# A change to a kernel

A Trainium2 kernel in Tile for eight cores. Each change is traced through the code before it is run; then its result is given, and at the end why.

## The inputs

From the reference program:

~~~python
kernel_name = 'mk_decoder_postln_d1_seqx_r4_13d3c4'
~~~

The reference program's inputs, by name, type and shape, before any split over the cores:

~~~text
x: bfloat16 [4, 1024, 256]
ctx_1024: bfloat16 [4, 154, 256]
L0_attn_A_log: bfloat16 [64]
L0_attn_B: bfloat16 [64, 256]
L0_attn_C: bfloat16 [256, 64]
L0_attn_D: bfloat16 [256]
L0_attn_delta: bfloat16 [256]
L0_attn_gamma: bfloat16 [256]
L0_attn_beta: bfloat16 [256]
L0_attn_freq_align: bfloat16 [256]
L0_attn_reward: bfloat16 [256]
L0_xattn_Wq: bfloat16 [256, 256]
L0_xattn_Wkv: bfloat16 [256, 512]
L0_xattn_Wout: bfloat16 [256, 256]
L0_xattn_bout: bfloat16 [256]
L0_ffn_w1_w: bfloat16 [1024, 256]
L0_ffn_w1_s: bfloat16 [1024]
L0_ffn_w2_w: bfloat16 [1024, 256]
L0_ffn_w2_s: bfloat16 [1024]
L0_ffn_h1_w: bfloat16 [1024, 1024]
L0_ffn_h1_s: bfloat16 [1024]
L0_ffn_h2_w: bfloat16 [1024, 1024]
L0_ffn_h2_s: bfloat16 [1024]
L0_ffn_w3_w: bfloat16 [256, 1024]
L0_ffn_w3_s: bfloat16 [256]
~~~

## The kernel

This version passes the check below. Parts that the changes do not touch are left out, as marked.

~~~python
import numpy as np
import ml_dtypes
import concourse.tile as tile
from concourse import bass, mybir
from concourse.kernels.custom_comms.mesh import (
    tile_mesh_allgather_device,
    tile_mesh_alltoall_device,
)
ACT = mybir.ActivationFunctionType
ALU = mybir.AluOpType
F32 = mybir.dt.float32
BF = mybir.dt.bfloat16
ALL = ("core_a", "core_b", "hbm")
GROUPS = [list(range(8))]
P = 128
EPS = 1e-5
SAFE = 240.0
def input_shard_spec():
    return {
        "ctx_1024": (("core_a", "core_b"), None, None),
        "L0_attn_C": (ALL, None),
        "L0_attn_D": (ALL,),
# ... lines 23 to 30 left out
def kernel(tc, ins, outs):
# ... lines 32 to 42 left out
    mask_d = nc.inline_tensor(mask_np.astype(bf16), "mask_c")
    qtk_np = np.stack([256 * np.arange(4)[None, :] + 2 * k + r for r in range(2)], 1).astype(np.float32)
    qtk_d = nc.inline_tensor(qtk_np, "qtk_c")
    hm_d = nc.inline_tensor((k // 16 == np.arange(6)[None, :]).astype(np.float32), "hm_c")
    hmk_np = np.stack(
        [(6 * g + k // 16 == np.arange(16)[None, :]) & (k < (96, 96, 64)[g]) for g in range(3)], 1
    ).astype(np.float32)
    hmk_d = nc.inline_tensor(hmk_np.astype(bf16), "hmk_c")
    from contextlib import ExitStack
    with ExitStack() as st:
        cp = st.enter_context(tc.sbuf_pool(name="const", bufs=1))
        wp = st.enter_context(tc.sbuf_pool(name="work", bufs=4))
        ps = st.enter_context(tc.psum_pool(name="ps", bufs=2))
        ssm = ExitStack()
        sp_ = ssm.enter_context(tc.sbuf_pool(name="ssm", bufs=1))
        alog = cp.tile([64, 1], BF, name="alog")
        nc.sync.dma_start(out=alog[:], in_=ins["L0_attn_A_log"][:].unsqueeze(1))
        dl0 = cp.tile([64, 1], BF, name="dl0")
        nc.scalar.dma_start(out=dl0[:], in_=ins["L0_attn_delta"][0:1].partition_broadcast(64))
        u = sp_.tile([P, 4, 8, 32], BF, name="u")
        va = cp.tile([P, 9, 16, 17], BF, name="va")
        vr = cp.tile([P, 4, 4, 17], BF, name="vr")
        cxT = cp.tile([P, 2, 160], BF, name="cxT")
        lb = [cp.tile([P, 2, 2, 256], BF, name=f"lb{i}") for i in range(2)]
        xv = x[:, :, bass.ds(pid * 32, 32)].rearrange("b (c p) d -> p (b c) d", p=P)
        uv = u[:].rearrange("p b c d -> p (b c) d")
        nc.sync.dma_start(out=uv[:, 0:16], in_=xv[:, 0:16])
        nc.gpsimd.dma_start(out=uv[:, 16:32], in_=xv[:, 16:32])
        ctn = cp.tile([32, 65], BF, name="ctn")
        nc.scalar.dma_start(out=ctn[:, 0:64], in_=ins["L0_attn_C"][:, :])
        nc.sync.dma_start(out=ctn[:, 64:65], in_=ins["L0_attn_D"][:].unsqueeze(1))
        fq = cp.tile([32, 1], BF, name="fq")
        nc.scalar.dma_start(out=fq[:], in_=ins["L0_attn_freq_align"][:].unsqueeze(1))
        rw = cp.tile([1, 32], BF, name="rw")
        nc.sync.dma_start(out=rw[:], in_=ins["L0_attn_reward"][:].unsqueeze(0))
        wtmp = cp.tile([1, 1], F32, name="wtmp")
        nc.vector.memset(wtmp[:], 0.0)
        nc.scalar.activation(out=wtmp[:], in_=wtmp[:], func=ACT.Exp)
        expo = sp_.tile([64, 256], F32, name="expo")
        nc.gpsimd.iota(expo[:, 0:128], [[-1, 128]], base=127, channel_multiplier=0, allow_small_or_imprecise_dtypes=True)
        nc.gpsimd.iota(expo[:, 128:256], [[1, 128]], base=1, channel_multiplier=0, allow_small_or_imprecise_dtypes=True)
        ident = cp.tile([P, P], BF, name="ident")
        nc.gpsimd.memset(ident[:], 1.0)
        nc.gpsimd.affine_select(
            out=ident[:], in_=ident[:], pattern=[[-1, P]], compare_op=ALU.is_equal, fill=0.0, base=0, channel_multiplier=1
        )
        rt = sp_.tile([65, 256], BF, name="rt")
        nc.vector.memset(rt[:], 0.0)
        nc.vector.memset(rt[64:65, 127:128], 1.0)
        e0 = sp_.tile([1, P], BF, name="e0")
        nc.vector.memset(e0[:], 0.0)
        nc.vector.memset(e0[:, 0:1], 1.0)
        rrow = sp_.tile([1, 2, 4, 8, 16], BF, name="rrow")
        nc.vector.memset(rrow[:], 0.0)
        hc = sp_.tile([64, 4, 8, 32], BF, name="hc")
        nc.vector.memset(hc[:], 0.0)
        RG = [96, 96, 64]
        wkp = cp.tile([P, 2, 3, P], BF, name="wkp")
        wqp = cp.tile([P, 2, 3, P], BF, name="wqp")
        kbias = cp.tile([P, 3], F32, name="kbias")
        nc.vector.memset(wkp[:], 0.0)
        nc.vector.memset(wqp[:], 0.0)
        nc.vector.memset(kbias[:], 0.0)
        nc.vector.memset(kbias[96:97, :], 1.0)
        nc.vector.memset(cxT[:], 0.0)
        nc.vector.memset(va[:, :, :, 16:17], 1.0)
        nc.vector.memset(vr[:], 0.0)
        for z_ in lb:
            nc.vector.memset(z_[:, :, :, 0:64], 0.0)
        gam = cp.tile([P, 256], BF, name="gam")
        nc.scalar.dma_start(out=gam[:], in_=ins["L0_attn_gamma"][:].partition_broadcast(P))
        bet = cp.tile([P, 256], BF, name="bet")
        nc.sync.dma_start(out=bet[:], in_=ins["L0_attn_beta"][:].partition_broadcast(P))
        xb = cp.tile([P, 8, 256], BF, name="xb")
        nc.sync.dma_start(
            out=xb[:],
            in_=x[bass.ds(bidx, 1), :, :].rearrange("o (c p) d -> p (o c) d", p=P),
        )
        w1n = cp.tile([P, 256], BF, name="w1n")
        nc.sync.dma_start(out=w1n[:], in_=ins["L0_ffn_w1_w"][:, :])
        w2n = cp.tile([P, 256], BF, name="w2n")
        nc.sync.dma_start(out=w2n[:], in_=ins["L0_ffn_w2_w"][:, :])
        h1n = cp.tile([P, 8, P], BF, name="h1n")
        nc.sync.dma_start(out=h1n[:], in_=ins["L0_ffn_h1_w"].rearrange("(o p) i -> p o i", p=P))
        h2n = cp.tile([P, 8, P], BF, name="h2n")
        nc.sync.dma_start(out=h2n[:], in_=ins["L0_ffn_h2_w"].rearrange("(o p) i -> p o i", p=P))
        w3n = cp.tile([P, 2, P], BF, name="w3n")
        nc.sync.dma_start(out=w3n[:], in_=ins["L0_ffn_w3_w"].rearrange("(o p) i -> p o i", p=P))
        s3 = cp.tile([P, 256], BF, name="s3")
        nc.sync.dma_start(out=s3[:], in_=ins["L0_ffn_w3_s"][:].partition_broadcast(P))
        wkv = cp.tile([P, 2, 512], BF, name="wkv")
        nc.sync.dma_start(out=wkv[:], in_=ins["L0_xattn_Wkv"].rearrange("(k p) o -> p k o", p=P))
        wq = cp.tile([P, 2, 256], BF, name="wq")
        nc.sync.dma_start(out=wq[:], in_=ins["L0_xattn_Wq"].rearrange("(k p) o -> p k o", p=P))
        cx = cp.tile([P, 2, 256], BF, name="cx")
        nc.sync.dma_start(out=cx[:, 0, :], in_=ctx[0, 0:128, :])
        nc.sync.dma_start(out=cx[0:26, 1, :], in_=ctx[0, 128:154, :])
        qtk = cp.tile([P, 4], F32, name="qtk")
        nc.gpsimd.dma_start(out=qtk[:], in_=qtk_d[:, bass.ds(par, 1), :].rearrange("k o t -> k (o t)"))
        hmk = cp.tile([P, 3, 16], BF, name="hmk")
        nc.gpsimd.dma_start(out=hmk[:], in_=hmk_d[:])
        hm = cp.tile([P, 6], F32, name="hm")
        nc.gpsimd.dma_start(out=hm[:], in_=hm_d[:])
        mask = cp.tile([P, 64], BF, name="mask")
        nc.sync.dma_start(out=mask[:], in_=mask_d[:, bass.ds(par, 1), :].rearrange("k o t -> k (o t)"))
        wo = cp.tile([P, 2, 256], BF, name="wo")
        nc.sync.dma_start(out=wo[:], in_=ins["L0_xattn_Wout"].rearrange("(k p) o -> p k o", p=P))
        bo = cp.tile([1, 256], BF, name="bo")
        nc.sync.dma_start(out=bo[:], in_=ins["L0_xattn_bout"][:].unsqueeze(0))
        sc = {}
        for nm in ("w1_s", "w2_s", "h1_s", "h2_s"):
            s = cp.tile([P, 8], BF, name="s" + nm)
            nc.sync.dma_start(out=s[:], in_=ins["L0_ffn_" + nm].rearrange("(o p) -> p o", p=P))
            sc[nm] = s
        la = cp.tile([64, 1], F32, name="la")
        nc.scalar.activation(out=la[:], in_=alog[:], func=ACT.Exp)
        nc.vector.scalar_tensor_tensor(out=la[:], in0=la[:], scalar=-1.0, in1=dl0[:], op0=ALU.mult, op1=ALU.mult)
        nc.scalar.activation(out=rt[0:64, 0:128], in_=expo[:, 0:128], func=ACT.Exp, scale=la[:, 0:1])
        wt = sp_.tile([64, P], BF, name="wt")
        a128 = cp.tile([64, 1], F32, name="a128")
        nc.scalar.activation(out=a128[:], in_=la[:], func=ACT.Exp, scale=128.0)
        nc.scalar.activation(out=wt[:], in_=expo[:, 128:256], func=ACT.Exp, scale=la[:, 0:1])
        nc.vector.tensor_scalar(out=ctn[:], in0=ctn[:], scalar1=fq[:, 0:1], scalar2=None, op0=ALU.mult)
        cps = ps.tile([65, 32], BF, name="cps", tag="mm")
        nc.tensor.transpose(cps[:], ctn[:], ident[0:32, 0:32])
        ctf = cp.tile([65, 32], BF, name="ctf")
        nc.vector.tensor_copy(out=ctf[:], in_=cps[:])
        vps = ps.tile([P, 64], BF, name="vps", tag="mm")
        nc.tensor.transpose(vps[:], rt[0:64, 0:128], ident[0:64, 0:64])
        vw = sp_.tile([P, 64], BF, name="vw")
        nc.vector.tensor_copy(out=vw[:], in_=vps[:])
        sps = ps.tile([64, 2, 512], F32, name="sps", tag="S")
        for h in range(2):
            nc.tensor.matmul(
                sps[:, h, :], vw[:], u[:, 2 * h : 2 * h + 2, :, :].rearrange("p b c d -> p (b c d)"),
                start=True, stop=True,
            )
        for b in range(4):
            nc.gpsimd.tensor_copy(out=rrow[:, :, b, 0, :], in_=rw[:].rearrange("o (h d) -> o h d", h=2))
        tt = sp_.tile([P, 32, P], BF, name="tt")
        for g in range(8):
            tp = ps.tile([P, 16, 32], F32, name="tp", tag=("mm", "pv")[g % 2])
            for i in range(16):
                p = g * 16 + i
                nc.tensor.matmul(tp[:, i, :], rt[:, 127 - p : 255 - p], ctf[:], start=True, stop=True)
            dst = tt[:, :, g * 16 : g * 16 + 16].rearrange("q d p -> q p d")
            if g in (2, 4, 6):
                nc.vector.tensor_copy(out=dst, in_=tp[:])
            else:
                nc.scalar.copy(out=dst, in_=tp[:])
        hst = sp_.tile([64, 8, 4, 32], F32, name="hst")
        sv = sps[:].rearrange("n h (b c d) -> n (h b) c d", b=2, c=8)
        for c in range(1, 8):
            if c == 1:
                nc.vector.tensor_copy(out=hst[:, c], in_=sv[:, :, 0, :])
            else:
                nc.vector.scalar_tensor_tensor(
                    out=hst[:, c], in0=hst[:, c - 1], scalar=a128[:, 0:1],
                    in1=sv[:, :, c - 1, :], op0=ALU.mult, op1=ALU.add,
                )
            hci = nc.gpsimd.tensor_tensor(
                out=hc[:, :, c, :], in0=hst[:, c], in1=ctf[0:64].unsqueeze(1).to_broadcast([64, 4, 32]), op=ALU.mult
            )
        snd = sp_.tile([P, 8, 8, 32], BF, name="snd")
        sw = snd[:].rearrange("p (b r) c d -> p r b c d", r=2)
        for dh in range(2):
            yps = ps.tile([P, 32, 16], F32, name="yps", tag="S")
            nc.tensor.matmul(
                yps[:].rearrange("p c d -> p (c d)"), e0[:],
                rrow[:, dh].rearrange("o b c d -> o (b c d)"), start=True, stop=True,
            )
            for d in range(16):
                nc.tensor.matmul(
                    yps[:, :, d], tt[:, dh * 16 + d, :],
                    u[:, :, :, dh * 16 + d].rearrange("p b c -> p (b c)"),
                    start=False, stop=True, skip_group_check=True,
                )
            nc.tensor.matmul(
                yps[:], wt[:],
                hc[:, :, :, dh * 16 : dh * 16 + 16].rearrange("n b c d -> n (b c) d"),
                start=False, stop=True, skip_group_check=True,
            )
            yv = yps[:].rearrange("p (b c) d -> p b c d", c=8)
            nc.vector.tensor_copy(out=sw[:, 0, :, :, dh * 16 : dh * 16 + 16], in_=yv)
            nc.scalar.copy(out=sw[:, 1, :, :, dh * 16 : dh * 16 + 16], in_=yv)
        with tc.issue_after(hci.ins):
            for wp_, w_ in ((wkp, wkv), (wqp, wq)):
                for g in range(3):
                    nc.gpsimd.tensor_copy(out=wp_[:, :, g, 0 : RG[g]], in_=w_[:, :, 96 * g : 96 * g + RG[g]])
            for i in range(4):
                xc = xb[:, 2 * i : 2 * i + 2, :]
                nc.gpsimd.tensor_tensor(out=xc, in0=xc, in1=bet[:].unsqueeze(1).to_broadcast([P, 2, 256]), op=ALU.add)
        rcv = cp.tile([P, 8, 8, 32], BF, name="rcv")
        tile_mesh_alltoall_device(
            tc, rcv[:].rearrange("p r c d -> p r (c d)"), snd[:].rearrange("p r c d -> p r (c d)"),
            replica_groups=GROUPS,
        )
        ssm.close()
        fp = st.enter_context(tc.sbuf_pool(name="ffn", bufs=2))
        wTa = cp.tile([P, 512], BF, name="wTa")
        wTb = cp.tile([P, 1024], BF, name="wTb")
        wTc = cp.tile([P, 1280], BF, name="wTc")
        tp = ps.tile([P, 4, P], BF, name="wtp", tag="mm")
        for i in range(4):
            nc.tensor.transpose(tp[:, i, :], (w1n, w2n)[i // 2][:, (i % 2) * P : (i % 2) * P + P], ident[:])
        nc.vector.tensor_copy(out=wTa[:], in_=tp[:].rearrange("p a b -> p (a b)"))
        for src, dst in ((h1n, wTb), (h2n, wTc)):
            tp = ps.tile([P, 8, P], BF, name="wtp", tag="mm")
            for i in range(8):
                nc.tensor.transpose(tp[:, i, :], src[:, i, :], ident[:])
            nc.vector.tensor_copy(out=dst[:, 0:1024], in_=tp[:].rearrange("p a b -> p (a b)"))
        tp = ps.tile([P, 2, P], BF, name="wtp", tag="mm")
        for i in range(2):
            nc.tensor.transpose(tp[:, i, :], w3n[:, i, :], ident[:])
        nc.vector.tensor_tensor(out=wTc[:, 1024:1280], in0=tp[:].rearrange("p a b -> p (a b)"), in1=s3[:], op=ALU.mult)
        wAa = cp.tile([P, 8, 512], BF, name="wAa")
        wAb = cp.tile([P, 8, 1024], BF, name="wAb")
        wAc = cp.tile([P, 8, 1280], BF, name="wAc")
        for src, dst in ((wTa, wAa), (wTb, wAb), (wTc, wAc)):
            tile_mesh_allgather_device(tc, dst[:], src[:], "R p f -> S p R f", replica_groups=GROUPS)
        def w_lhsT(nm, kb, o):
            if nm == "w1_w":
                return wAa[:, o, kb * P : kb * P + P]
            if nm == "w2_w":
                return wAa[:, o, 256 + kb * P : 256 + kb * P + P]
            return (wAb if nm == "h1_w" else wAc)[:, kb, o * P : o * P + P]
        s1h = cp.tile([P, 8], F32, name="s1h")
        nc.gpsimd.tensor_scalar(out=s1h[:], in0=sc["w1_s"][:], scalar1=0.5, scalar2=None, op0=ALU.mult)
        s12 = cp.tile([P, 8], F32, name="s12")
        nc.gpsimd.tensor_tensor(out=s12[:], in0=s1h[:], in1=sc["w2_s"][:], op=ALU.mult)
        for nm in ("h1_s", "h2_s"):
            sf = cp.tile([P, 8], F32, name="f" + nm)
            nc.gpsimd.tensor_copy(out=sf[:], in_=sc[nm][:])
            sc[nm] = sf
        nhalf = cp.tile([P, 8], F32, name="nhalf")
        nc.gpsimd.memset(nhalf[:], -0.5)
        ones1 = cp.tile([1, P], BF, name="ones1")
        nc.gpsimd.memset(ones1[:], 1.0)
        zrow = cp.tile([1, 512], BF, name="zrow")
        nc.gpsimd.memset(zrow[:], 0.0)
        def ln_stats(src_list, n, name):
            mv = wp.tile([P, n, 2], F32, name="mv" + name, tag="mv")
            for i, s in enumerate(src_list):
                stt = wp.tile([P, 6], F32, name="st", tag="st")
                nc.vector.bn_stats(out=stt[:], in_=s)
                nc.vector.bn_aggr(out=mv[:, i, :], in_=stt[:])
            rs = wp.tile([P, n], F32, name="rs" + name, tag="rs")
            nc.vector.tensor_scalar(out=rs[:], in0=mv[:, :, 1], scalar1=EPS, scalar2=None, op0=ALU.add)
            nc.gpsimd.tensor_tensor(out=rs[:], in0=rs[:], in1=nhalf[:, 0:n], op=ALU.pow)
            return mv, rs
        def neg_mr(mv, rs, n):
            nm_ = wp.tile([P, n], F32, name="nmr", tag="nmr")
            nc.vector.scalar_tensor_tensor(
                out=nm_[:], in0=mv[:, :, 0], scalar=-1.0, in1=rs[:], op0=ALU.mult, op1=ALU.mult
            )
            return nm_
        kT = cp.tile([P, 3, 1184], BF, name="kT")
        qT = cp.tile([P, 3, 512], BF, name="qT")
        qm = cp.tile([P, 16, 512], BF, name="qm")
        kx = cp.tile([P, 3, 2], F32, name="kx")
        qx = cp.tile([P, 3, 2], F32, name="qx")
        tp = ps.tile([P, 2, 160], BF, name="ctp", tag="mm")
        for kb in range(2):
            nc.tensor.transpose(tp[:, kb, 0:128], cx[:, 0, kb * P : kb * P + P], ident[:])
            nc.tensor.transpose(tp[:, kb, 128:154], cx[0:26, 1, kb * P : kb * P + P], ident[0:26, 0:26])
        nc.scalar.copy(out=cxT[:, :, 0:154], in_=tp[:, :, 0:154])
        for g in range(3):
            pc = ps.tile([P, 160], F32, name="pc", tag="mm")
# ... lines 311 to 313 left out
        pv0 = ps.tile([P, 256], F32, name="pv0", tag="mm")
        for kb in range(2):
            nc.tensor.matmul(pv0[:], cxT[:, kb, 0:128], wkv[:, kb, 256:512], start=kb == 0, stop=kb == 1)
        nc.scalar.copy(out=va[:, 8, :, 0:16], in_=pv0[:].rearrange("p (h d) -> p h d", h=16))
        prv = ps.tile([32, 256], F32, name="prv", tag="mm")
        for kb in range(2):
            nc.tensor.matmul(prv[:], cxT[:, kb, 128:160], wkv[:, kb, 256:512], start=kb == 0, stop=kb == 1)
        rstage = cp.tile([32, 16, 17], BF, name="rstage")
        nc.gpsimd.memset(rstage[:], 0.0)
        nc.gpsimd.memset(rstage[0:26, :, 16:17], 1.0)
        nc.scalar.copy(out=rstage[:, :, 0:16], in_=prv[:].rearrange("p (h d) -> p h d", h=16))
# ... lines 325 to 329 left out
        x1T = cp.tile([P, 2, 1024], BF, name="x1T")
        xoT = cp.tile([P, 2, 512], BF, name="xoT")
        z = cp.tile([P, 8, 256], BF, name="z")
        def scale_rows(dst, src, mv, rs, i):
            nc.vector.tensor_scalar(
                out=dst, in0=src, scalar1=mv[:, i, 0:1], scalar2=rs[:, i : i + 1], op0=ALU.subtract, op1=ALU.mult
            )
        def ln_first(hh):
            return ln_stats([rcv[:, :, 4 * hh + i, :] for i in range(4)], 4, "a")
        def ln_second(hh, st_):
            mv, rs = st_
            tt_ = (nc.vector, nc.gpsimd)[hh].tensor_tensor
            if hh:
                nmr = neg_mr(mv, rs, 4)
            for p2 in range(2):
                zz = z[:, 4 * hh + 2 * p2 : 4 * hh + 2 * p2 + 2, :]
                for i in range(2):
                    c, k_ = 4 * hh + 2 * p2 + i, 2 * p2 + i
                    zc = z[:, c, :].rearrange("p (r d) -> p r d", r=8)
                    if hh:
                        nc.scalar.activation(
                            out=zc, in_=rcv[:, :, c, :], func=ACT.Identity,
                            scale=rs[:, k_ : k_ + 1], bias=nmr[:, k_ : k_ + 1],
                        )
                    else:
                        scale_rows(zc, rcv[:, :, c, :], mv, rs, k_)
                tt_(out=zz, in0=zz, in1=gam[:].unsqueeze(1).to_broadcast([P, 2, 256]), op=ALU.mult)
                tt_(out=zz, in0=zz, in1=xb[:, 4 * hh + 2 * p2 : 4 * hh + 2 * p2 + 2, :], op=ALU.add)
            return ln_stats([z[:, 4 * hh + i, :] for i in range(4)], 4, "b")
        def x1_rows(hh, st_):
            mv, rs = st_
            for p2 in range(2):
                s = 2 * hh + p2
                for i in range(2):
                    scale_rows(z[:, 2 * s + i, :], z[:, 2 * s + i, :], mv, rs, 2 * p2 + i)
                tp = ps.tile([P, 2, 256], BF, name="xtp", tag="mm")
                for i in range(2):
                    for kb in range(2):
                        nc.tensor.transpose(
                            tp[:, kb, i * P : (i + 1) * P], z[:, 2 * s + i, kb * P : (kb + 1) * P], ident[:]
                        )
                nc.scalar.copy(out=x1T[:, :, 256 * s : 256 * s + 256], in_=tp[:])
                if hh == 0:
                    nc.vector.tensor_copy(
                        out=xoT[:, :, 128 * s : 128 * s + 128], in_=tp[:, :, bass.ds(par, 128, step=2)]
                    )
                else:
                    nc.gpsimd.tensor_copy(
                        out=xoT[:, :, 128 * s : 128 * s + 128], in_=x1T[:, :, bass.ds(par + 256 * s, 128, step=2)]
                    )
        def project(hh):
            k0, q0 = 512 * hh, 256 * hh
            for g in range(3):
                pk = ps.tile([P, 512], F32, name="pk", tag=("S", "mm")[hh])
                for kb in range(2):
                    nc.tensor.matmul(pk[:], wkp[:, kb, g, :], x1T[:, kb, k0 : k0 + 512], start=kb == 0, stop=kb == 1)
                nc.scalar.activation(
                    out=kT[:, g, 160 + k0 : 672 + k0], in_=pk[:], func=ACT.Identity, bias=kbias[:, g : g + 1]
                )
                pq = ps.tile([P, 256], F32, name="pq", tag=("pv", "mm")[hh])
                for kb in range(2):
                    nc.tensor.matmul(pq[:], wqp[:, kb, g, :], xoT[:, kb, q0 : q0 + 256], start=kb == 0, stop=kb == 1)
                nc.scalar.copy(out=qT[:, g, q0 : q0 + 256], in_=pq[:])
                nh = (6, 6, 4)[g]
                na = (2, 2, 1)[g] if hh == 0 else 0
                for i in range(nh - na, nh):
                    nc.scalar.activation(
                        out=qm[:, 6 * g + i, q0 : q0 + 256], in_=pq[:], func=ACT.Copy, scale=hm[:, i : i + 1]
                    )
                for i in range(nh - na):
                    nc.vector.tensor_scalar(
                        out=qm[:, 6 * g + i, q0 : q0 + 256], in0=qT[:, g, q0 : q0 + 256],
                        scalar1=hm[:, i : i + 1], scalar2=None, op0=ALU.mult,
                    )
        def maxima(hh, g):
            q0 = 256 * hh
            nc.vector.tensor_reduce(
                out=kx[:, g, hh : hh + 1], in_=kT[:, g, 672 * hh : 672 * hh + 672 - 160 * hh],
                axis=mybir.AxisListType.X, op=ALU.max, apply_absolute_value=True,
            )
            nc.vector.tensor_reduce(
                out=qx[:, g, hh : hh + 1], in_=qT[:, g, q0 : q0 + 256], axis=mybir.AxisListType.X,
                op=ALU.max, apply_absolute_value=True,
            )
        def bound():
            kxm = cp.tile([P, 3], F32, name="kxm")
            nc.vector.tensor_reduce(out=kxm[:], in_=kx[:], axis=mybir.AxisListType.X, op=ALU.max)
            nc.vector.tensor_scalar(out=kxm[:], in0=kxm[:], scalar1=1e15, scalar2=None, op0=ALU.min)
            qxm = cp.tile([P, 3], F32, name="qxm")
            nc.vector.tensor_reduce(out=qxm[:], in_=qx[:], axis=mybir.AxisListType.X, op=ALU.max)
            prod = cp.tile([P, 3], BF, name="prod")
            nc.vector.scalar_tensor_tensor(
                out=prod[:], in0=qxm[:], scalar=1e15, in1=kxm[:], op0=ALU.min, op1=ALU.mult
            )
            bp = ps.tile([1, 16], F32, name="bp", tag="mm")
            for g in range(3):
                nc.tensor.matmul(bp[:], prod[:, g : g + 1], hmk[:, g, :], start=g == 0, stop=g == 2)
            bmx = cp.tile([1, 1], F32, name="bmx")
            nc.vector.tensor_reduce(out=bmx[:], in_=bp[:], axis=mybir.AxisListType.X, op=ALU.max)
            flag = cp.tile([1, 1], mybir.dt.int32, name="flag")
            nc.vector.tensor_scalar(out=flag[:], in0=bmx[:], scalar1=SAFE, scalar2=None, op0=ALU.is_gt)
            return flag
        def values(hh):
            for c in range(4 * hh, 4 * hh + 4):
                pvv = ps.tile([P, 256], F32, name="pvv", tag="mm")
                for kb in range(2):
                    nc.tensor.matmul(
                        pvv[:], x1T[:, kb, c * P : c * P + P], wkv[:, kb, 256:512], start=kb == 0, stop=kb == 1
                    )
                nc.scalar.copy(out=va[:, c, :, 0:16], in_=pvv[:].rearrange("p (h d) -> p h d", h=16))
        NPB = 3
        zb = []
        for i in range(NPB):
            zb.append(cp.tile([P, 2, 512], BF, name=f"pb{i}"))
        x2 = cp.tile([P, 4, 256], BF, name="x2")
        x2T = cp.tile([P, 2, 512], BF, name="x2T")
        fin = cp.tile([P, 4, 256], BF, name="fin")
        prem = cp.tile([P, 4, 512], BF, name="prem")
        def leftover(H, gp):
            sp = ps.tile([P, 2, 256], F32, name="spr", tag="S")
            for a_ in range(2):
                for i in range(4):
                    h = 4 * (2 * gp + a_) + i
                    nc.tensor.matmul(
                        sp[32 * i : 32 * i + 32, a_, :], kT[:, h // 6, 128:160], qm[:, h, 256 * H : 256 * H + 256],
                        start=True, stop=True, tile_position=(0, 32 * i),
                    )
            nc.scalar.activation(
                out=prem[:, 2 * gp : 2 * gp + 2, 256 * H : 256 * H + 256], in_=sp[:], func=ACT.Exp, scale=0.25
            )
        cnt = [0]
        lcnt = [0]
        pvs = []
        last_exp = [None]
        def attention(H):
            ttag = ("mm", "S")[H]
            pv = []
            def open_pv():
                for i in range(2):
                    bank = ps.tile([P, 512], F32, name=f"pv{i}", tag="pv")
                    nc.tensor.matmul(bank[:, 0:272], zrow[:, 0:128], zrow[:, 0:272], start=True, stop=True)
                    pv.append(bank[:, 0:272].rearrange("p (h e) -> p h e", h=16))
                    banks.append(bank)
                pvs.append(pv)
            banks = []
            q0 = 256 * H
            nfull = 4 * H
            blocks = [8] + list(range(nfull)) + [nfull]
            pieces = [blocks[i : i + 2] for i in range(0, len(blocks), 2)]
            def keys(c, h):
                o = 0 if c == 8 else 160 + c * P
                return kT[:, h // 6, o : o + P]
            def queries(h, a, b):
                return qm[:, h, q0 + a : q0 + b]
            def acc(sl, h, p_, c):
                nc.tensor.matmul(pv[sl][:, h, :], p_, va[:, c, h, :], start=False, stop=True, skip_group_check=True)
            m1 = mask[:].unsqueeze(1).to_broadcast([P, 2, 64])
            for hp in range(8):
                h0 = 2 * hp
                for piece in pieces + [None]:
                    sp = ps.tile([P, 2, 512], F32, name="sp", tag="S")
                    if piece is None:
                        pb = lb[lcnt[0] % 2]
                        lcnt[0] += 1
                    else:
                        pb = zb[cnt[0] % NPB]
                        cnt[0] += 1
                    for j in range(2):
# ... lines 498 to 504 left out
                        else:
                            for i, o in ((3, 0), (2, 64), (1, 192)):
# ... lines 507 to 509 left out
                                )
                    if piece is None:
                        ei = nc.scalar.activation(
                            out=pb[:, :, :, 64:256], in_=sp[:, :, 0:384].rearrange("p j (a c) -> p j a c", a=2),
                            func=ACT.Exp, scale=0.25,
                        )
                        for a_, o in ((0, 64), (0, 128), (1, 64)):
                            nc.vector.tensor_tensor(
                                out=pb[:, :, a_, o : o + 64], in0=pb[:, :, a_, o : o + 64], in1=m1, op=ALU.mult
                            )
                    else:
                        n = 256 * len(piece)
                        ei = nc.scalar.activation(out=pb[:, :, 0:n], in_=sp[:, :, 0:n], func=ACT.Exp, scale=0.25)
                        if piece[-1] == nfull:
                            o = 256 * (len(piece) - 1)
                            nc.vector.tensor_tensor(
                                out=pb[:, :, o : o + 64], in0=pb[:, :, o : o + 64], in1=m1, op=ALU.mult
                            )
                    last_exp[0] = ei.ins
                    if not pv:
                        yield
                        open_pv()
                    if H == 9:
                        warm = pb[:, 1, 0:240] if piece is not None else pb[:, 1, 0, 0:240]
                        for i in range(2):
                            nc.tensor.matmul(
                                banks[i][:, 272:512], ident[:], warm, start=True, stop=True, skip_group_check=True
                            )
                    for j in range(2):
                        h = h0 + j
                        if piece is not None:
                            for bi, c in enumerate(piece):
                                for sl in range(2):
                                    o = 256 * bi + 128 * sl
                                    acc(sl, h, pb[:, j, o : o + 128], c)
                        else:
                            acc(1, h, pb[:, j, 0, 0:128], nfull + 3)
                            acc(1, h, pb[:, j, 0, 128:256], nfull + 2)
                            acc(0, h, pb[:, j, 1, 0:128], nfull + 1)
                            acc(1, h, pb[:, j, 1, 128:256], nfull + 1)
                    if piece is None and hp in (2, 4):
                        leftover(H, hp // 2 - 1)
                    yield
            for sl in range(2):
                s = 2 * H + sl
                for g in range(4):
                    nc.tensor.matmul(
                        pv[sl][:, 4 * g : 4 * g + 4, :].rearrange("p h e -> p (h e)"),
                        prem[:, g, s * P : s * P + P],
                        vr[:, g].rearrange("p i e -> p (i e)"), start=False, stop=True, skip_group_check=True,
                    )
            for sl in range(2):
                s = 2 * H + sl
                rc = wp.tile([P, 16], F32, name="rc", tag="rc")
                nc.vector.reciprocal(out=rc[:], in_=pv[sl][:, :, 16])
                o_ = wp.tile([P, 256], BF, name="o_", tag="o_")
# ... lines 566 to 569 left out
                otp = ps.tile([P, 2, P], BF, name="otp", tag=ttag)
                for kb in range(2):
                    nc.tensor.transpose(otp[:, kb, :], o_[:, kb * P : kb * P + P], ident[:])
                oT = wp.tile([P, 2, P], BF, name="oT", tag="oT")
                nc.vector.tensor_copy(out=oT[:], in_=otp[:])
                pr2 = ps.tile([P, 256], F32, name="pr2", tag=ttag)
# ... lines 576 to 588 left out
                xtp = ps.tile([P, 2, P], BF, name="x2p", tag=ttag)
# ... lines 590 to 593 left out
        def guard(flag):
            fv = nc.values_load(flag[0:1, 0:1], min_val=0, max_val=1)
            with tc.If(fv > 0):
                kio = fp.tile([P, 1024], F32, name="kio", tag="stg", bufs=1)
# ... lines 598 to 603 left out
                with tc.For_i(0, 16, 1) as hv:
                    gv = hv // 6
                    def flat(ap):
                        return ap.rearrange("p o q -> p (o q)")
                    def keys(a, b):
                        return flat(kT[:, bass.ds(gv, 1), a:b])
                    def qh(a, b):
                        return flat(qm[:, bass.ds(hv, 1), a:b])
                    def acc(sl, p_, c):
                        nc.tensor.matmul(
                            flat(pv[sl][:, bass.ds(hv, 1), :]), p_, flat(va[:, c, bass.ds(hv, 1), :]),
                            start=False, stop=True, skip_group_check=True,
                        )
                    mall = wp.tile([P, 4, 2], F32, name="mall", tag="mall", bufs=1)
                    for s in range(4):
                        sm = ps.tile([P, 2, 512], F32, name="sm", tag="S")
# ... lines 620 to 624 left out
                        mk = fp.tile([P, 1024], F32, name="mk", tag="mk", bufs=1)
# ... lines 626 to 634 left out
                        sx = ps.tile([P, 160], F32, name="sx", tag="mm")
# ... lines 636 to 639 left out
                    mneg = wp.tile([P, 4], BF, name="mneg", tag="mneg", bufs=1)
# ... lines 641 to 643 left out
                    mt = ps.tile([1, 512], F32, name="mt", tag="mm")
# ... lines 645 to 647 left out
                    sp = ps.tile([P, 2, 512], F32, name="sp", tag="S")
# ... lines 649 to 676 left out
        def ffn(H):
            tags = ("mm",) if H == 0 else ("mm", "pv", "S")
            tc_ = [0]
            def tag():
                tc_[0] += 1
                return tags[tc_[0] % len(tags)]
            xs = x2T[:, :, 256 * H : 256 * H + 256]
            h0 = fp.tile([P, 8, 256], BF, name="h0", tag="h0")
            for o in range(8):
                ab = ps.tile([P, 2, 256], F32, name="ab", tag=tag())
# ... lines 687 to 691 left out
                th = fp.tile([P, 256], F32, name="th", tag="th")
                nc.scalar.activation(out=th[:], in_=ab[:, 0, :], func=ACT.Tanh, scale=s1h[:, o : o + 1])
                t1 = fp.tile([P, 256], F32, name="t1", tag="t1")
# ... lines 695 to 702 left out
            for nm, snm in (("h1_w", "h1_s"), ("h2_w", "h2_s")):
                hn = fp.tile([P, 8, 256], BF, name="h" + nm, tag="h" + nm, bufs=1)
                staged = H == 0 and nm == "h1_w"
                if staged:
                    stg = fp.tile([P, 8, 256], F32, name="stg", tag="stg", bufs=1)
                for o in range(8):
                    pp = ps.tile([P, 256], F32, name="pp", tag=tag())
# ... lines 710 to 726 left out
            for sl in range(2):
                s = 2 * H + sl
                pf = ps.tile([P, 256], F32, name="pf", tag=tag())
# ... lines 730 to 733 left out
                for kb in range(2):
                    nc.tensor.matmul(
                        pf[:, kb * P : kb * P + P], x2T[:, kb, s * P : s * P + P], ident[:],
                        start=False, stop=True, skip_group_check=True,
                    )
                lns.append((s, pf) + ln_stats([pf[:]], 1, "d"))
                if sl == 0:
                    yield
            for s, pf, mv, rs in lns:
                nc.vector.tensor_scalar(
                    out=fin[:, s, :], in0=pf[:], scalar1=mv[:, 0, 0:1], scalar2=rs[:, 0:1],
                    op0=ALU.subtract, op1=ALU.mult,
                )
                yield
        def gather(s):
            fall = fp.tile([P, 8, 256], BF, name=f"fall{s}", tag="fall", bufs=2)
            tile_mesh_allgather_device(tc, fall[:], fin[:, s, :], "R p f -> S p R f", replica_groups=GROUPS)
            fv_ = fall[:].rearrange("p (b r) d -> p b (r d)", r=2)
            for i, eng in enumerate((nc.sync, nc.scalar)):
                eng.dma_start(out=outv[s][:, 2 * i : 2 * i + 2], in_=fv_[:, 2 * i : 2 * i + 2])
        sa0 = ln_first(0)
        sa1 = ln_first(1)
        sb0 = ln_second(0, sa0)
        x1_rows(0, sb0)
        project(0)
        values(0)
        att0 = attention(0)
        for i in range(3):
            next(att0)
        sb1 = ln_second(1, sa1)
        x1_rows(1, sb1)
        for i in range(3, 6):
            next(att0)
        project(1)
        for g in range(3):
            maxima(0, g)
        for i in range(6, 10):
            next(att0)
        for g in range(3):
            maxima(1, g)
        flag = bound()
        values(1)
        for i in range(10, 17):
            next(att0)
        guard(flag)
        att1 = attention(1)
        next(att1)
        for _ in att0:
            pass
        f0 = ffn(0)
        n0 = 0
        for i in range(32):
            next(att1)
            if i >= 4 and n0 < 16 and (i % 2 == 1 or i > 20):
                next(f0)
                n0 += 1
        next(f0)
        for _ in att1:
            next(f0)
        for _ in f0:
            pass
# ... lines 795 to 804 left out
~~~

## The check

Each version is built for the chip and then run in the instruction-level simulator with its race detector on. The run must end, and the outputs must be finite and agree with the reference within bounds. A version can fail by a data race, a semaphore race, a deadlock, NaN or inf, wrong values, a read of memory that it has not written, or a refusal by the build. The simulator fills memory that was never written with NaN and refuses most reads of bytes that still belong to an earlier tile. Tile gives a tile its slot at its first write; tiles of one tag take their slots in the order in which the code first writes them, while other ready work may be reordered; a deadlock over slots is found when the kernel is built. The race detector takes semaphore waits and drains, with what follows from them, as order. Queue order serves between TensorE's matmuls and transposes, except in the row-tile case below; on another engine it does not order a compute instruction's write after an earlier compute instruction's read, whatever the distance. It also counts as data races, when nothing orders them, two engines on one PSUM bank and 32-partition quadrant, reads included; two matmuls from different row tiles of one tiling mode into one bank and quadrant; and two Pool instructions in which different Q7 cores both read or both write the same 16 partitions, the cores being counted from each operand's start partition. A wait on an engine's compute instruction covers its earlier compute instructions. Most reads of SBUF or PSUM bytes last written under another tensor's name are refused, padding included.

## Change 1, to the kernel above

~~~diff
--- before.py
+++ after.py
@@ -64,16 +64,16 @@
         vr = cp.tile([P, 4, 4, 17], BF, name="vr")
         cxT = cp.tile([P, 2, 160], BF, name="cxT")
         lb = [cp.tile([P, 2, 2, 256], BF, name=f"lb{i}") for i in range(2)]
+        ctn = cp.tile([32, 65], BF, name="ctn")
+        fq = cp.tile([32, 1], BF, name="fq")
+        rw = cp.tile([1, 32], BF, name="rw")
         xv = x[:, :, bass.ds(pid * 32, 32)].rearrange("b (c p) d -> p (b c) d", p=P)
         uv = u[:].rearrange("p b c d -> p (b c) d")
-        nc.sync.dma_start(out=uv[:, 0:16], in_=xv[:, 0:16])
         nc.gpsimd.dma_start(out=uv[:, 16:32], in_=xv[:, 16:32])
-        ctn = cp.tile([32, 65], BF, name="ctn")
         nc.scalar.dma_start(out=ctn[:, 0:64], in_=ins["L0_attn_C"][:, :])
         nc.sync.dma_start(out=ctn[:, 64:65], in_=ins["L0_attn_D"][:].unsqueeze(1))
-        fq = cp.tile([32, 1], BF, name="fq")
         nc.scalar.dma_start(out=fq[:], in_=ins["L0_attn_freq_align"][:].unsqueeze(1))
-        rw = cp.tile([1, 32], BF, name="rw")
+        nc.sync.dma_start(out=uv[:, 0:16], in_=xv[:, 0:16])
         nc.sync.dma_start(out=rw[:], in_=ins["L0_attn_reward"][:].unsqueeze(0))
         wtmp = cp.tile([1, 1], F32, name="wtmp")
         nc.vector.memset(wtmp[:], 0.0)
@@ -100,15 +100,6 @@
         wkp = cp.tile([P, 2, 3, P], BF, name="wkp")
         wqp = cp.tile([P, 2, 3, P], BF, name="wqp")
         kbias = cp.tile([P, 3], F32, name="kbias")
-        nc.vector.memset(wkp[:], 0.0)
-        nc.vector.memset(wqp[:], 0.0)
-        nc.vector.memset(kbias[:], 0.0)
-        nc.vector.memset(kbias[96:97, :], 1.0)
-        nc.vector.memset(cxT[:], 0.0)
-        nc.vector.memset(va[:, :, :, 16:17], 1.0)
-        nc.vector.memset(vr[:], 0.0)
-        for z_ in lb:
-            nc.vector.memset(z_[:, :, :, 0:64], 0.0)
         gam = cp.tile([P, 256], BF, name="gam")
         nc.scalar.dma_start(out=gam[:], in_=ins["L0_attn_gamma"][:].partition_broadcast(P))
         bet = cp.tile([P, 256], BF, name="bet")
@@ -170,7 +161,17 @@
         vps = ps.tile([P, 64], BF, name="vps", tag="mm")
         nc.tensor.transpose(vps[:], rt[0:64, 0:128], ident[0:64, 0:64])
         vw = sp_.tile([P, 64], BF, name="vw")
-        nc.vector.tensor_copy(out=vw[:], in_=vps[:])
+        vwi = nc.vector.tensor_copy(out=vw[:], in_=vps[:])
+        with tc.issue_after(vwi.ins):
+            nc.vector.memset(wkp[:], 0.0)
+            nc.vector.memset(wqp[:], 0.0)
+            nc.vector.memset(kbias[:], 0.0)
+            nc.vector.memset(kbias[96:97, :], 1.0)
+            nc.vector.memset(cxT[:], 0.0)
+            nc.vector.memset(va[:, :, :, 16:17], 1.0)
+            nc.vector.memset(vr[:], 0.0)
+            for z_ in lb:
+                nc.vector.memset(z_[:, :, :, 0:64], 0.0)
         sps = ps.tile([64, 2, 512], F32, name="sps", tag="S")
         for h in range(2):
             nc.tensor.matmul(
@@ -204,7 +205,7 @@
                 out=hc[:, :, c, :], in0=hst[:, c], in1=ctf[0:64].unsqueeze(1).to_broadcast([64, 4, 32]), op=ALU.mult
             )
         snd = sp_.tile([P, 8, 8, 32], BF, name="snd")
-        sw = snd[:].rearrange("p (b r) c d -> p r b c d", r=2)
+        sw = snd[:].rearrange("p (b r) c d -> p b r c d", r=2)
         for dh in range(2):
             yps = ps.tile([P, 32, 16], F32, name="yps", tag="S")
             nc.tensor.matmul(
@@ -217,14 +218,17 @@
                     u[:, :, :, dh * 16 + d].rearrange("p b c -> p (b c)"),
                     start=False, stop=True, skip_group_check=True,
                 )
-            nc.tensor.matmul(
+            ymi = nc.tensor.matmul(
                 yps[:], wt[:],
                 hc[:, :, :, dh * 16 : dh * 16 + 16].rearrange("n b c d -> n (b c) d"),
                 start=False, stop=True, skip_group_check=True,
             )
             yv = yps[:].rearrange("p (b c) d -> p b c d", c=8)
-            nc.vector.tensor_copy(out=sw[:, 0, :, :, dh * 16 : dh * 16 + 16], in_=yv)
-            nc.scalar.copy(out=sw[:, 1, :, :, dh * 16 : dh * 16 + 16], in_=yv)
+            for i, cpy in enumerate((nc.vector.tensor_copy, nc.scalar.copy)):
+                cpy(
+                    out=sw[:, 2 * i : 2 * i + 2, :, :, dh * 16 : dh * 16 + 16],
+                    in_=yv[:, 2 * i : 2 * i + 2].unsqueeze(2).to_broadcast([P, 2, 2, 8, 16]),
+                )
         with tc.issue_after(hci.ins):
             for wp_, w_ in ((wkp, wkv), (wqp, wq)):
                 for g in range(3):
@@ -237,24 +241,25 @@
             tc, rcv[:].rearrange("p r c d -> p r (c d)"), snd[:].rearrange("p r c d -> p r (c d)"),
             replica_groups=GROUPS,
         )
-        ssm.close()
-        fp = st.enter_context(tc.sbuf_pool(name="ffn", bufs=2))
         wTa = cp.tile([P, 512], BF, name="wTa")
         wTb = cp.tile([P, 1024], BF, name="wTb")
         wTc = cp.tile([P, 1280], BF, name="wTc")
-        tp = ps.tile([P, 4, P], BF, name="wtp", tag="mm")
-        for i in range(4):
-            nc.tensor.transpose(tp[:, i, :], (w1n, w2n)[i // 2][:, (i % 2) * P : (i % 2) * P + P], ident[:])
-        nc.vector.tensor_copy(out=wTa[:], in_=tp[:].rearrange("p a b -> p (a b)"))
-        for src, dst in ((h1n, wTb), (h2n, wTc)):
-            tp = ps.tile([P, 8, P], BF, name="wtp", tag="mm")
-            for i in range(8):
-                nc.tensor.transpose(tp[:, i, :], src[:, i, :], ident[:])
-            nc.vector.tensor_copy(out=dst[:, 0:1024], in_=tp[:].rearrange("p a b -> p (a b)"))
-        tp = ps.tile([P, 2, P], BF, name="wtp", tag="mm")
-        for i in range(2):
-            nc.tensor.transpose(tp[:, i, :], w3n[:, i, :], ident[:])
-        nc.vector.tensor_tensor(out=wTc[:, 1024:1280], in0=tp[:].rearrange("p a b -> p (a b)"), in1=s3[:], op=ALU.mult)
+        with tc.issue_after(ymi.ins):
+            tp = ps.tile([P, 4, P], BF, name="wtp", tag="mm")
+            for i in range(4):
+                nc.tensor.transpose(tp[:, i, :], (w1n, w2n)[i // 2][:, (i % 2) * P : (i % 2) * P + P], ident[:])
+            nc.vector.tensor_copy(out=wTa[:], in_=tp[:].rearrange("p a b -> p (a b)"))
+            for src, dst in ((h1n, wTb), (h2n, wTc)):
+                tp = ps.tile([P, 8, P], BF, name="wtp", tag="mm")
+                for i in range(8):
+                    nc.tensor.transpose(tp[:, i, :], src[:, i, :], ident[:])
+                nc.vector.tensor_copy(out=dst[:, 0:1024], in_=tp[:].rearrange("p a b -> p (a b)"))
+            tp = ps.tile([P, 2, P], BF, name="wtp", tag="mm")
+            for i in range(2):
+                nc.tensor.transpose(tp[:, i, :], w3n[:, i, :], ident[:])
+            nc.vector.tensor_tensor(out=wTc[:, 1024:1280], in0=tp[:].rearrange("p a b -> p (a b)"), in1=s3[:], op=ALU.mult)
+        ssm.close()
+        fp = st.enter_context(tc.sbuf_pool(name="ffn", bufs=2))
         wAa = cp.tile([P, 8, 512], BF, name="wAa")
         wAb = cp.tile([P, 8, 1024], BF, name="wAb")
         wAc = cp.tile([P, 8, 1280], BF, name="wAc")
@@ -377,30 +382,30 @@
                     nc.gpsimd.tensor_copy(
                         out=xoT[:, :, 128 * s : 128 * s + 128], in_=x1T[:, :, bass.ds(par + 256 * s, 128, step=2)]
                     )
-        def project(hh):
+        def project(hh, g):
             k0, q0 = 512 * hh, 256 * hh
-            for g in range(3):
-                pk = ps.tile([P, 512], F32, name="pk", tag=("S", "mm")[hh])
-                for kb in range(2):
-                    nc.tensor.matmul(pk[:], wkp[:, kb, g, :], x1T[:, kb, k0 : k0 + 512], start=kb == 0, stop=kb == 1)
+            pk = ps.tile([P, 512], F32, name="pk", tag=("S", "mm")[hh])
+            for kb in range(2):
+                nc.tensor.matmul(pk[:], wkp[:, kb, g, :], x1T[:, kb, k0 : k0 + 512], start=kb == 0, stop=kb == 1)
+            nc.scalar.activation(
+                out=kT[:, g, 160 + k0 : 672 + k0], in_=pk[:], func=ACT.Identity, bias=kbias[:, g : g + 1]
+            )
+            pq = ps.tile([P, 256], F32, name="pq", tag=("pv", "mm")[hh])
+            for kb in range(2):
+                nc.tensor.matmul(pq[:], wqp[:, kb, g, :], xoT[:, kb, q0 : q0 + 256], start=kb == 0, stop=kb == 1)
+            nc.scalar.copy(out=qT[:, g, q0 : q0 + 256], in_=pq[:])
+            nh = (6, 6, 4)[g]
+            na = (2, 2, 1)[g] if hh == 0 else 0
+            for i in range(nh - na, nh):
                 nc.scalar.activation(
-                    out=kT[:, g, 160 + k0 : 672 + k0], in_=pk[:], func=ACT.Identity, bias=kbias[:, g : g + 1]
-                )
-                pq = ps.tile([P, 256], F32, name="pq", tag=("pv", "mm")[hh])
-                for kb in range(2):
-                    nc.tensor.matmul(pq[:], wqp[:, kb, g, :], xoT[:, kb, q0 : q0 + 256], start=kb == 0, stop=kb == 1)
-                nc.scalar.copy(out=qT[:, g, q0 : q0 + 256], in_=pq[:])
-                nh = (6, 6, 4)[g]
-                na = (2, 2, 1)[g] if hh == 0 else 0
-                for i in range(nh - na, nh):
-                    nc.scalar.activation(
-                        out=qm[:, 6 * g + i, q0 : q0 + 256], in_=pq[:], func=ACT.Copy, scale=hm[:, i : i + 1]
-                    )
-                for i in range(nh - na):
-                    nc.vector.tensor_scalar(
-                        out=qm[:, 6 * g + i, q0 : q0 + 256], in0=qT[:, g, q0 : q0 + 256],
-                        scalar1=hm[:, i : i + 1], scalar2=None, op0=ALU.mult,
-                    )
+                    out=qm[:, 6 * g + i, q0 : q0 + 256], in_=pq[:], func=ACT.Copy, scale=hm[:, i : i + 1]
+                )
+            for i in range(nh - na):
+                mi = nc.vector.tensor_scalar(
+                    out=qm[:, 6 * g + i, q0 : q0 + 256], in0=qT[:, g, q0 : q0 + 256],
+                    scalar1=hm[:, i : i + 1], scalar2=None, op0=ALU.mult,
+                )
+            return mi.ins
         def maxima(hh, g):
             q0 = 256 * hh
             nc.vector.tensor_reduce(
@@ -469,9 +474,7 @@
                     bank = ps.tile([P, 512], F32, name=f"pv{i}", tag="pv")
                     nc.tensor.matmul(bank[:, 0:272], zrow[:, 0:128], zrow[:, 0:272], start=True, stop=True)
                     pv.append(bank[:, 0:272].rearrange("p (h e) -> p h e", h=16))
-                    banks.append(bank)
                 pvs.append(pv)
-            banks = []
             q0 = 256 * H
             nfull = 4 * H
             blocks = [8] + list(range(nfull)) + [nfull]
@@ -529,12 +532,6 @@
                     if not pv:
                         yield
                         open_pv()
-                    if H == 9:
-                        warm = pb[:, 1, 0:240] if piece is not None else pb[:, 1, 0, 0:240]
-                        for i in range(2):
-                            nc.tensor.matmul(
-                                banks[i][:, 272:512], ident[:], warm, start=True, stop=True, skip_group_check=True
-                            )
                     for j in range(2):
                         h = h0 + j
                         if piece is not None:
@@ -755,19 +752,26 @@
         sa1 = ln_first(1)
         sb0 = ln_second(0, sa0)
         x1_rows(0, sb0)
-        project(0)
+        mi = project(0, 0)
         values(0)
         att0 = attention(0)
-        for i in range(3):
+        next(att0)
+        next(att0)
+        project(0, 1)
+        next(att0)
+        with tc.issue_after(mi):
+            sb1 = ln_second(1, sa1)
+        next(att0)
+        project(0, 2)
+        next(att0)
+        x1_rows(1, sb1)
+        for i in range(5, 7):
             next(att0)
-        sb1 = ln_second(1, sa1)
-        x1_rows(1, sb1)
-        for i in range(3, 6):
-            next(att0)
-        project(1)
+        for g in range(3):
+            project(1, g)
         for g in range(3):
             maxima(0, g)
-        for i in range(6, 10):
+        for i in range(7, 10):
             next(att0)
         for g in range(3):
             maxima(1, g)
~~~

### Trace

1. The diff, hunk by hunk.
 - Loads: `ctn`, `fq` and `rw` are declared earlier; the sync load of `uv[:, 0:16]` follows two small loads.
 - Memsets of `wkp`, `wqp`, `kbias`, `cxT`, `va`, `vr` and `lb` move behind `vwi` under `tc.issue_after`.
 - `sw` becomes `p b r c d`; VectorE and ScalarE each copy two batches of `yps` (tag S) with a broadcast over r.
 - Weight transposes (tag mm) go under `issue_after(ymi.ins)`; `ssm.close()` and pool `ffn` come after them.
 - `project` takes `g` and returns its last VectorE instruction. Its tags stay: `pk` in S or mm, `pq` in pv or mm.
 - The `H == 9` block and `banks` go.
 - The driver interleaves `project(0, 1)`, `project(0, 2)`, `ln_second(1)` and `x1_rows(1)` with `next(att0)`.

2. Loads. Do the bytes of `ctn` have a writer before `tensor_scalar(out=ctn[:] ...)`? Columns 0:64 come from the scalar load and 64:65 from the sync load, both earlier in the code. `uv` halves 0:16 and 16:32 are both still loaded before the first matmul on `u`. Tile derives the waits from these accesses, so the changed order of the loads alters timing only.

3. Memsets. Does any moved memset now follow a data write it would erase? `wkp` and `wqp` get data in the gpsimd copies under `issue_after(hci.ins)`, later. `cxT[:, :, 0:154]`, `va[..., 0:16]` and `lb[..., 64:256]` are filled much later. The only lines moved past are the small SSM setup ones, none of which touches these tiles. The edge from `vwi` points forward: `vwi` needs `vps`, which needs `rt`, whose own memset did not move. No backward edge arises.

4. The copies into `snd`. Do two broadcast copies cover the same elements as before? For i=0, `sw[:, 0:2, :, :, 0:16]` is [128, 2, 2, 8, 16]; the input `yv[:, 0:2]` is [128, 2, 8, 16], unsqueezed and broadcast to the same shape. Row b*2+r receives batch b for both r, and i=1 covers batches 2 and 3. Four free dims at most, with (b r) mergeable in the output and (c d) in the input, and fp32 is read from PSUM. Both engines read one bank of `yps`; the Trainium skill says reads against reads collide too in a bank and quadrant, but Tile serializes same-bank accesses by two engines within a tensor. This closes.

5. Weight transposes. `ymi` is the dh=1 matmul after the loop, traced before the block, so TensorE transposes queue behind it. VectorE copies in the block receive no edge, since they are not on `ymi`'s engine. The mm tiles are `wtp` four times, each evacuated by one VectorE op. `ssm` tiles have no reader later than the alltoall. Nothing waits backward.

6. The removed block. `attention` is called with H 0 and 1 only, so `H == 9` was never true; `banks` had no other printed reader.

7. Generator positions for H=0. `nfull` is 0, `blocks` is [8, 0], `pieces` is [[8, 0]], so each hp has two trips. next 1: hp 0, scores and exp, then `if not pv: yield`. next 2: `open_pv()`, accumulations, yield. next 3: hp 0 None. next 4: hp 1 piece. next 5: hp 1 None. next 6 and 7: hp 2, ending with `leftover(0, 0)`, heads 0 to 7. next 8: hp 3, heads 6 and 7, g=1. next 14: hp 6, heads 12 and 13, g=2. `project(0, 1)` stands after next 2 and `project(0, 2)` after next 4, so data order holds: g=1 is written before next 7, g=2 before `leftover(0, 1)` at next 11. Counts 2+1+1+1+2+3 give 10, then 7 more, 17 as before.

8. Slots of tag pv. Is a slot free when `project(0, 1)` first writes `pq`? The pool is `psum_pool(name="ps", bufs=2)`, and `tag=("pv", "mm")[hh]` gives pv for hh=0. First writes in code order: `tp` for g=1, 3, 5, 7; `pq` of `project(0, 0)`; at next 2, `pv0` and `pv1`; then `pq` of `project(0, 1)`. `tp` and the first `pq` are released by their copies, so `pv0` and `pv1` take both slots. The second `pq` needs one of those back.

9. When does `pv0` end? `acc(sl, h, ...)` writes both banks for every head up to 15, the `prem` matmuls follow, then `nc.vector.reciprocal(... in_=pv[sl][:, :, 16])` reads them after the last hp. `pvs` also hands them to `guard` (partly left out; not needed here). So release needs at least heads 6 and 7 accumulated.

10. What do those accumulations need? Head 6 uses `pb` from the exp of scores of `kT[:, 1, ...]` and `qm[:, 6, ...]`. `qm[:, 6]` is written from `qT[:, 1, 0:256]`, which is `nc.scalar.copy(out=qT[:, g, ...], in_=pq[:])`, from the very `pq` that waits. The cycle is: `pq` of g=1 waits for release of `pv0`; that waits for head 6's accumulation; that waits for `qm[:, 6]`; that waits for `pq`.

11. Can reordering escape it? Tiles of one tag take slots in the order of their first writes in the code, so `pq` cannot go ahead of `pv0` and `pv1`. The old driver traced all three `pq` tiles in `project(0)` before `att0` was created. `project(1, g)` uses mm, so it is not caught.

12. `issue_after(mi)` around `ln_second(1, sa1)` adds VectorE edges to an instruction of `project(0, 0)` already traced; it is acyclic on its own.

13. Weighing: steps 2 to 6 and 12 close. The slot cycle of steps 8 to 11 does not depend on timing or data and is met when the build schedules slots, before any simulated value. The forecast is a deadlock over the two pv slots.

Verdict before the run: it deadlocks (chance of passing: 3 in 100).

### Result

The version deadlocked.

~~~text
concourse.bass_interp.DeadlockException: Deadlock detected!
Tile pq_700 (needed by I-701, InstMatmult from kernel.py::395) is waiting for a slot of tag 'pv' of pool 'ps' (bufs=2); all of that tag's slots are held by pv0_684, pv1_686.
If the tiles on a line above must be live at the same time, raise bufs= for their tag or give some of them another tag.
Core 0, ins I-702, InstMatmult from kernel.py::395 deadlocked waiting for instruction I-701, InstMatmult from kernel.py::395 to start in instruction I-702
Core 0, ins I-703, InstTensorCopy from kernel.py::396 deadlocked waiting for instruction I-702, InstMatmult from kernel.py::395 to complete in instruction I-703
Core 0, ins I-704, InstActivation from kernel.py::400 deadlocked waiting for instruction I-703, InstTensorCopy from kernel.py::396 to start in instruction I-704
Core 0, ins I-705, InstActivation from kernel.py::400 deadlocked waiting for instruction I-704, InstActivation from kernel.py::400 to start in instruction I-705
Core 0, ins I-706, InstTensorScalarPtr from kernel.py::404 deadlocked waiting for instruction I-703, InstTensorCopy from kernel.py::396 to complete in instruction I-706
Core 0, ins I-707, InstTensorScalarPtr from kernel.py::404 deadlocked waiting for instruction I-703, InstTensorCopy from kernel.py::396 to complete in instruction I-707
Core 0, ins I-775, InstMatmult from kernel.py::395 deadlocked waiting for instruction I-701, InstMatmult from kernel.py::395 to start in instruction I-775
Core 0, ins I-776, InstMatmult from kernel.py::395 deadlocked waiting for instruc
~~~

## Trying a fix

Steps 8 to 11 found this fault. `pq_700` is the `pq` of `project(0, 1)`; `pv0_684` and `pv1_686` hold both pv slots. Later `pq` tiles need a tag that attention does not hold throughout. Tag mm, which `project(1, g)` already uses, also covers `project(0, 2)`.

~~~diff
--- before.py
+++ after.py
@@ -391,5 +391,5 @@
                 out=kT[:, g, 160 + k0 : 672 + k0], in_=pk[:], func=ACT.Identity, bias=kbias[:, g : g + 1]
             )
-            pq = ps.tile([P, 256], F32, name="pq", tag=("pv", "mm")[hh])
+            pq = ps.tile([P, 256], F32, name="pq", tag="mm")
             for kb in range(2):
                 nc.tensor.matmul(pq[:], wqp[:, kb, g, :], xoT[:, kb, q0 : q0 + 256], start=kb == 0, stop=kb == 1)
~~~

Every `pq` now takes an mm slot, whose neighbours in code order, `pvv` and `xtp`, are evacuated without waiting for attention, and `otp` comes only after the last head. `pk` in S follows score tiles that their exp releases. The bank total is unchanged, since mm keeps two one-bank slots. The remaining risk is a fault that the deadlock hid, such as the broadcast copies into `snd`; it looks small. Chance of passing: 88 in 100.

The patched version passed the check.

The run confirms that the build now finds a slot for each `pq` and that change 1 passes with one tag altered; the patched version was not run on a chip. It does not prove any hunk alone. The patch cures the fault. It gives up separate slots: the `pq` tiles of `project(0, g)` now share the two `mm` slots with `pvv` and `xtp`. No other printed `pv` tile is first written while attention holds both slots and needs it.

## Why change 1 failed

The rule comes from the check: tiles of one tag take slots in the order of their first writes. A tile first written after others that hold all its tag's slots must not be something that their release needs.

In the first kernel the same tag was safe because `project(0)` wrote all three `pq` tiles before `att0` existed.

On a chip. The build stops while the instructions are being ordered, so no program exists and nothing reaches a chip.

The trace in hindsight. The forecast was right, by the right cause. Steps 8 to 10 decided it: both `pv` slots taken at the second `next`, then the loop through head 6.

Three side statements are false. Step 1, "follows two small loads": in the code the sync load of `uv[:, 0:16]` now follows three, two into `ctn` and one into `fq`, and only one of them, that of `ctn[:, 64:65]`, is on the sync queue. Step 3, "The only lines moved past are the small SSM setup ones": the memsets also pass the loads from `gam` to the `sc` loop, none of which touches these tiles. Step 8, "released by their copies": the first `pq` is also read by two scaled activations.

The score matmuls of step 10 are left out; `keys` and `queries` imply them. The patched version retains the edits of steps 2 to 6 and 12.

To carry over. When producer calls are moved in between steps of a generator that holds accumulators, check whether any producer tile is first written after the accumulators have taken all the slots of its tag, and whether releasing the accumulators needs that producer's result.
